# A change to a kernel

A Trainium2 kernel in raw Bass. Each change is traced through the code before it is run; then its result is given, and at the end why.

## The inputs

From the reference program:

~~~python
kernel_name = 'mk_perceiver_d2_seqx_r8_040a48'
~~~

The reference program's inputs, by name, type and shape:

~~~text
x: float32 [16, 64, 128]
ctx_1024: float32 [16, 1601, 128]
L0_xattn_wq: float32 [128, 128]
L0_xattn_bq: float32 [128]
L0_xattn_wk: float32 [128, 128]
L0_xattn_bk: float32 [128]
L0_xattn_wv: float32 [128, 128]
L0_xattn_bv: float32 [128]
L0_xattn_wo: float32 [128, 128]
L0_xattn_bo: float32 [128]
L0_attn_W_KQV: float32 [384, 128]
L0_attn_W_O: float32 [128, 128]
L0_ffn_router_w: float32 [8, 128]
L0_ffn_w1: float32 [128, 1024]
L0_ffn_w2: float32 [1024, 128]
L1_xattn_ln1_w: float32 [128]
L1_xattn_ln1_b: float32 [128]
L1_xattn_ln2_w: float32 [128]
L1_xattn_ln2_b: float32 [128]
L1_xattn_Wq: float32 [128, 1024]
L1_xattn_Wkv: float32 [128, 2048]
L1_xattn_Wo: float32 [1024, 128]
L1_attn_time_decay: float32 [16, 1]
L1_attn_time_first: float32 [16, 1]
L1_attn_time_mix: float32 [1, 1, 128]
L1_attn_Wk: float32 [128, 128]
L1_attn_Wv: float32 [128, 128]
L1_attn_Wr: float32 [128, 128]
L1_attn_Wo: float32 [128, 128]
L1_ffn_w1: float32 [128, 512]
L1_ffn_b1: float32 [512]
L1_ffn_w2: float32 [512, 128]
L1_ffn_b2: float32 [128]
~~~

## The kernel

This version passes the check below. Parts that the changes do not touch are left out, as marked.

~~~python
import math
from contextlib import ExitStack
import concourse.bass as bass
from concourse import mybir
ALU = mybir.AluOpType
ACT = mybir.ActivationFunctionType
AX_X = mybir.AxisListType.X
F32 = mybir.dt.float32
F32R = mybir.dt.float32r
U32 = mybir.dt.uint32
P = 128
D = 128
BATCH, SEQ, CTX = 16, 64, 1601
TOKENS = BATCH * SEQ
TOK_TILES = TOKENS // P
HEADS = 16
PAIRS = HEADS // 2
QUAD = 4
QUADS = PAIRS // QUAD
FULL = CTX // P
TAIL = CTX - FULL * P
BANK = 512
CHUNKS = 4
BODIES = BATCH // 2
SLOTS = 2 * PAIRS
# ... lines 26 to 48 left out
def number_jobs(jobs, n_before):
    table = {}
    for kind in ("first", "mid", "last"):
        found, n = {}, 0
        for s in range(SLOTS):
            m, slot = divmod(s, PAIRS)
# ... lines 55 to 71 left out
def attend(nc, g, lay, ctx):
# ... lines 73 to 130 left out
    def _(pool):
# ... lines 132 to 140 left out
        def body(k, kind):
            for m in range(2):
                if not (kind == "first" and m == 0):
                    make_diag(4 * k + 2 * m - 1, own.number_after(k, kind, PAIRS * m - 3, "a"))
                if not (kind == "last" and m == 1):
                    lay.pool_prepare(pool, k, kind, m)
                make_diag(4 * k + 2 * m, None if kind == "first" and m == 0 else own.number_after(k, kind, PAIRS * m + 1, "a"))
# ... lines 148 to 154 left out
        make_diag(2 * BATCH - 1, own.number_after(BODIES - 1, "last", 13, "a"))
    @block.tensor
    def _(pe):
# ... lines 158 to 174 left out
        def weigh_values(k, i, part):
            e, q = DUOS * k + i, 4 * k + i // 2
            m, u = quad_of(i // 2)
            if part == 0:
# ... lines 179 to 183 left out
            last = lay.pe_values(pe, m, i % 2, range(7 * part, 7 * part + 7))
            last.then_inc(pv_done, 1)
        def body(k, kind):
            for s in range(SLOTS):
                m, n = divmod(s, PAIRS)
                u, j = divmod(n, QUAD)
# ... lines 190 to 207 left out
                i, part = ((s - 3) // 2, 0) if s % 2 else ((s - 4) // 2, 1)
                if not (kind == "first" and i < 0):
                    weigh_values(k, i, part)
# ... lines 211 to 222 left out
        pe.wait_ge(exp_done, BATCH * PAIRS * 2)
# ... lines 224 to 232 left out
    def _(act):
# ... lines 234 to 241 left out
        def at(k, kind, s, pos):
            if (s, pos) in table[kind]:
                what, n = table[kind][s, pos]
                take(what, base(kind, k) + n, (s // PAIRS + 1) % 2, 4 * k + (s - 5) // QUAD)
# ... lines 246 to 284 left out
        take(("norm",), base("last", BODIES - 1) + len(table["last"]), 0, 2 * BATCH - 1)
    @block.vector
    def _(dve):
# ... lines 288 to 290 left out
        def low_halves(k, s, c):
# ... lines 292 to 294 left out
            if c < 3:
                part = (slice(None), slice(4 * c, 4 * c + 4), slice(P * j, P * j + P))
                last = nc.vector.tensor_tensor(p_lo[u][part], turn_ps[c % 2][:].rearrange("p (t q) -> p t q", t=4), p_hi[u][part].bitcast(F32), ALU.subtract)
            else:
                part = (slice(0, TAIL), slice(12, 14), slice(P * j, P * j + P))
                last = nc.vector.tensor_tensor(p_lo[u][part], turn_ps[1][0:TAIL, 0:2 * P].rearrange("p (t q) -> p t q", t=2),
                                               p_hi[u][part].bitcast(F32), ALU.subtract)
# ... lines 302 to 355 left out
        denominators(2 * BATCH - 1, 1)
# ... lines 357 to 359 left out
OCTETS = 2 * BATCH
# ... lines 361 to 369 left out
def job_at(n, s):
# ... lines 371 to 377 left out
    return (what, c, b) if b < BATCH else None
# ... lines 379 to 381 left out
def max_units_at(n, s):
    if n == 0 and s <= 3:
        return [("max", 1, i) for i in range(4 * s, min(4 * s + 4, UNITS))]
    octet, at = divmod(STEPS * n + s + 3, STEPS)
# ... lines 386 to 401 left out
def cross_attention_0(nc, g, dram):
# ... lines 403 to 409 left out
    with ExitStack() as ctx:
# ... lines 411 to 432 left out
        val = [sb(f"val{m}", [P, TILES_A, PAIRS, V_COLS]) for m in range(2)]
# ... lines 434 to 477 left out
        def octet_of(n):
            b, u = divmod(n, QUADS)
# ... lines 480 to 489 left out
        def _(sp):
# ... lines 491 to 495 left out
            def stack_part(b, group, i):
                part = (k_hi, k_lo, k_hi)[i]
                sp.dma_start(stack[32 * i:32 * i + 32, b % 2, group, 0:CTX].bitcast(F32), part[32 * group:32 * group + 32, :].bitcast(F32)).then_inc(stacked[group // 2], 16)
# ... lines 499 to 530 left out
            for b in range(BATCH):
                if b + 1 < BATCH:
# ... lines 533 to 550 left out
        def _(pool):
# ... lines 552 to 590 left out
            for n in range(OCTETS):
                if n % 2 == 0 and n // 2 + 2 < BATCH:
# ... lines 593 to 600 left out
        def _(pe):
# ... lines 602 to 615 left out
            def side_product(side):
# ... lines 617 to 637 left out
                elif what == "shift":
# ... lines 639 to 644 left out
            def weigh_values(t):
                n, s = divmod(t, STEPS)
# ... lines 647 to 657 left out
            def scratch_job(job):
# ... lines 659 to 671 left out
                elif what == "k":
# ... lines 673 to 681 left out
                elif what == "q":
# ... lines 683 to 753 left out
            for n in range(OCTETS):
                for s in range(STEPS):
# ... lines 756 to 760 left out
                    elif s % 2 == 0 and s:
# ... lines 762 to 769 left out
        def _(act):
# ... lines 771 to 781 left out
            def take(job):
# ... lines 783 to 788 left out
                elif what == "k":
# ... lines 790 to 793 left out
                elif what == "q":
                    act.wait_ge(q_split, GROUPS + c - 1)
                    nc.scalar.activation(q_raw[c % 2][:], scratch[0:ONES_AT], ACT.Identity, bias=bqs[:, c:c + 1], scale=SCALE).then_inc(job_taken, 1)
                else:
                    n, rows = (4, P) if c < 3 else (1, TAIL)
                    nc.scalar.activation(val[b % 2][0:rows, 4 * c:4 * c + n, :, 0:16],
                                         scratch[0:rows, 0:n * D].rearrange("p (t j r) -> p t j r", t=n, j=PAIRS), ACT.Copy).then_inc(job_taken, 1)
# ... lines 801 to 826 left out
            for c in range(CHUNKS):
                n, rows = (4, P) if c < 3 else (1, TAIL)
                act.wait_ge(first_values, c + 1)
                nc.scalar.activation(val[0][0:rows, 4 * c:4 * c + n, :, 0:16],
                                     value_bank(c)[0:rows, 0:n * D].rearrange("p (t j r) -> p t j r", t=n, j=PAIRS), ACT.Copy).then_inc(first_taken, 1)
# ... lines 832 to 845 left out
        def _(dve):
            def take_side(side):
# ... lines 848 to 867 left out
                elif what == "shift":
# ... lines 869 to 986 left out
    f.stats, f.mean_var = sb("ctx_stats", [P, FULL + 1, 6]), sb("ctx_mean_var", [P, FULL + 1, 2])
# ... lines 988 to 1006 left out
def load_fold_weights(sp, g, dram, loaded):
    sp.dma_start(g.fold_raw[:, 0:PAIRS, :], dram.L1_xattn_Wq.rearrange("d (n k) -> d n k", k=P)).then_inc(loaded, 16)
    for i in range(2):
        blocks = slice(i * PAIRS, i * PAIRS + PAIRS)
        sp.dma_start(g.fold_raw[:, PAIRS:3 * PAIRS, :][:, blocks, :],
                     dram.L1_xattn_Wkv.rearrange("d (n k) -> d n k", k=P)[:, blocks, :]).then_inc(loaded, 16)
    sp.dma_start(g.fold_raw[:, 3 * PAIRS:4 * PAIRS, :], dram.L1_xattn_Wo.rearrange("(n k) d -> k n d", k=P)).then_inc(loaded, 16)
# ... lines 1014 to 1031 left out
def rest_of_layer_0(nc, g, dram):
    SCALE = E0 ** -0.5
    LAST = TOK_TILES + 2
    HALF = EXPERTS // 2
    with ExitStack() as ctx:
# ... lines 1037 to 1052 left out
        prob_t = sb("prob_t", [P, PAIRS, P])
        rden, attn = sb("rden", [P, PAIRS, 2]), sb("attn", [P, PAIRS, 16])
# ... lines 1055 to 1062 left out
        fold_t = sb("fold_t", [P, 3 * PAIRS, P])
# ... lines 1064 to 1096 left out
        TURNED = 3 * PAIRS
        GROUPS = TURNED // 4
        f_turned, f_made = sem("f_turned"), sem("f_made")
        c_loaded, c_pads, c_half, c_stat, c_aggr, c_eps, c_next = (sem(n) for n in ("c_loaded", "c_pads", "c_half", "c_stat", "c_aggr", "c_eps", "c_next"))
# ... lines 1101 to 1103 left out
        first, LAT = g.first, FULL + 1
# ... lines 1105 to 1134 left out
        def _(pool):
# ... lines 1136 to 1190 left out
            for t in range(LAST + 1):
# ... lines 1192 to 1221 left out
                elif t == 2:
                    centred_context()
                elif t == 3:
                    weighted_context(0)
                    weighted_context(1)
                elif t == 4:
                    split_first_queries()
                    weighted_context(2)
                elif t == 5:
                    weighted_context(3)
                    high_values()
                elif t == 6:
                    low_values()
        @block.tensor
        def _(pe):
            def turn(out, rows):
                return nc.tensor.transpose(out, rows, ident)
            def queries(e, part, bank):
                for i in range(4):
                    mm = nc.tensor.matmul(bank[:, P * i:P * i + P], g.qk[:, 4 * part + i, :], lat_t[:], start=True, stop=True)
# ... lines 1242 to 1249 left out
            def project(a):
                if a:
                    pe.wait_ge(v_bd_done, a)
                for i in range(2 * QUADS):
                    u, part = divmod(i, 2)
                    mm = nc.tensor.matmul(x1_ps, g.act_t[:, u, part, P * a:P * a + P], g.wo_half[:, u, part],
# ... lines 1256 to 1263 left out
            def fold(i):
# ... lines 1265 to 1270 left out
                for n in range(2):
                    m = 2 * (i // 2) + n
                    nc.tensor.matmul(h_ps[:, i % 2, P * n:P * n + P], fold_t[half, m, :], fold_t[half, PAIRS + m, :], start=True, stop=True)
                    last = nc.tensor.matmul(h_ps[:, i % 2, 2 * P + P * n:3 * P + P * n], fold_t[half, 2 * PAIRS + m, :],
# ... lines 1275 to 1279 left out
            for t in range(LAST + 1):
# ... lines 1281 to 1298 left out
                if e is not None:
                    pe.wait_ge(lat_copied, e + 1)
                    for part in range(2):
                        if c is not None:
                            pe.wait_ge(relu_done, 2 * c + part + 1)
                        else:
                            pe.wait_ge(q_copied, 4 * e)
                        queries(e, part, h_ps[:, part])
# ... lines 1307 to 1340 left out
                if b is not None:
# ... lines 1342 to 1344 left out
                    for i in range(PAIRS):
                        if i % 4 == 0:
                            pe.wait_ge(p_copied, 2 * b + i // 4 + 1)
                        group, pair = divmod(i, 2)
# ... lines 1349 to 1351 left out
                if c is not None:
                    for i in range(EXPERTS):
                        bank, at = divmod(i, HALF)
# ... lines 1355 to 1396 left out
                if e is not None:
                    for part in range(2):
                        if c is not None:
                            pe.wait_ge(mixed, EXPERTS * c + HALF * part + HALF)
                        else:
                            pe.wait_ge(q_copied, 4 * e + part + 1)
                        queries(e, 2 + part, h_ps[:, part])
# ... lines 1404 to 1422 left out
        def _(sc_e):
            def copy(out, in_, done, **kw):
                nc.scalar.activation(out, in_, ACT.Copy, **kw).then_inc(done, 1)
            def take_queries(e, part, bank):
                sc_e.wait_ge(q_made, 4 * e + part + 1)
                copy(q_out[e % 2][:, :, 4 * part:4 * part + 4, :], bank.rearrange("p (h b q) -> p b h q", h=4, b=2), q_copied, scale=SEQ ** -0.5)
# ... lines 1429 to 1444 left out
            for t in range(LAST + 1):
# ... lines 1446 to 1474 left out
                if e is not None:
# ... lines 1476 to 1479 left out
                    for part in range(2):
                        take_queries(e, part, h_ps[:, part])
# ... lines 1482 to 1487 left out
                if c is not None:
                    for i in range(2):
                        sc_e.wait_ge(relu_done, 2 * c + i + 1)
                        part = act[:, HALF * i:HALF * i + HALF, :]
                        nc.scalar.activation(part, part, ACT.Square).then_inc(act_done, 1)
# ... lines 1493 to 1499 left out
                if e is not None:
                    for part in range(2):
                        take_queries(e, 2 + part, h_ps[:, part])
# ... lines 1503 to 1516 left out
        def _(dve):
# ... lines 1518 to 1520 left out
            def statistics(i, n, rows, gain, floor):
                nc.vector.bn_stats(stats[i][:], rows).then_inc(stat_done[i], 1)
                dve.wait_ge(stat_done[i], n + 1)
                nc.vector.bn_aggr(mean_var[i][:], stats[i][:]).then_inc(aggr_done[i], 1)
                dve.wait_ge(aggr_done[i], n + 1)
                ts(eps[i][:], mean_var[i][:, 1:2], gain, floor, ALU.mult, ALU.add).then_inc(eps_done[i], 1)
# ... lines 1527 to 1560 left out
            def input_statistics(a):
                dve.wait_ge(x1_done, a + 1)
                statistics(0, a, x1[a % 2][:], 1.0, LN_EPS)
# ... lines 1564 to 1574 left out
            for t in range(LAST + 1):
# ... lines 1576 to 1646 left out
                if b is not None:
# ... lines 1648 to 1654 left out
                    for i in range(2):
# ... lines 1656 to 1658 left out
                        tt(attn[rows].rearrange("p m (h n) -> p m h n", h=2), pv[:, :, 0:16].rearrange("p m (h n) -> p m h n", h=2),
                           rden[rows].unsqueeze(3).broadcast_to([SEQ, PAIRS, 2, E0]), ALU.mult).then_inc(attn_done, 1)
                if c is not None:
                    for i in range(EXPERTS):
                        bank, at = divmod(i, HALF)
# ... lines 1664 to 1672 left out
                    statistics(2, c, g.x_tok[:, c, :], 1.0 + LN_EPS, LN_EPS * LN_EPS)
                if b is not None:
# ... lines 1675 to 1677 left out
                    statistics(1, b, x2[b % 2][:], 1.0, LN_EPS)
# ... lines 1679 to 1701 left out
    last = GROUPS - 1
# ... lines 1703 to 1711 left out
        unmix, decay, first, tiny = sb("unmix", [P, 1]), sb("decay", [P, 1]), sb("first", [P, 1]), sb("tiny", [P, 1])
# ... lines 1713 to 2011 left out
def cross_attention_1(nc, g, dram):
# ... lines 2013 to 2020 left out
    with ExitStack() as ctx:
# ... lines 2022 to 2107 left out
        def pool_prepare(pool, k, kind, m):
            b = 2 * k + m + 1
            first = kind == "first" and m == 0
            if not first:
                pool.wait_ge(lay.own.scores_ready, (b - 1) * PAIRS * CHUNKS)
# ... lines 2113 to 2131 left out
                                               g.consts[0:rows, C_IDENT:C_IDENT + rows])
                return last
            pe.wait_ge(own.pv_taken, 4 * k)
            for h in range(HEADS):
                last = nc.tensor.matmul(own.scratch[:, 0:D], t.u_t[:, h], g.wvo[:, h, :], start=(h == 0), stop=(h == HEADS - 1))
            return last
        def pe_operands_ready(pe, k, kind, m, u):
            if u == 0 and not (kind == "first" and m == 0):
                pe.wait_ge(t.q_split, 2 * (2 * k + m))
                pe.wait_ge(lay.own.scratch_free, lay.own.number_after(k, kind, PAIRS * m - 2, "b"))
        def pe_values_ready(pe, b):
            if b:
                pe.wait_ge(t.v_split, CHUNKS * b)
        lay.pe_values_ready = pe_values_ready
        def pe_values(pe, m, u, tiles):
            for i in tiles:
                rows = lay.tiles[i][0] if i < LAT else TAIL
                out, v_hi, v_lo = lay.own.pv_ps[:, DUO * P * u:DUO * P * u + DUO * P], t.v_hi[m][0:rows, i, :], t.v_lo[m][0:rows, i, :]
                nc.tensor.matmul(out, v_lo, lay.own.p_hi[u][0:rows, i, :], start=(i == 0), stop=False)
                nc.tensor.matmul(out, v_hi, lay.own.p_hi[u][0:rows, i, :], start=False, stop=False)
                last = nc.tensor.matmul(out, v_hi, lay.own.p_lo[u][0:rows, i, :], start=False, stop=(i == LAT))
            return last
        lay.pe_start, lay.pe_job = pe_start, pe_job
        def split_diag(pool, q, rden, ident, diag_done):
            wait_apart(pool, lay.own.rden_done, q + 1, t.pool_waits)
            nc.gpsimd.tensor_copy(t.rden_hi[:], rden[:]).then_inc(t.rden_split, 1)
            pool.wait_ge(t.rden_split, 2 * q + 1)
            nc.gpsimd.tensor_tensor(t.rden_lo[:], rden[:], t.rden_hi[:].bitcast(F32), ALU.subtract).then_inc(t.rden_split, 1)
            pool.wait_ge(t.rden_split, 2 * q + 2)
            for out, part in ((t.diag_hi, t.rden_hi[:].bitcast(F32)), (t.diag_lo, t.rden_lo[:])):
                last = nc.gpsimd.tensor_tensor(out[:], ident.unsqueeze(1).broadcast_to([P, QUAD, P]),
                                               part.unsqueeze(2).broadcast_to([P, QUAD, P]), ALU.mult)
            last.then_inc(diag_done, 1)
        def pe_norm(pe, diag):
            nc.tensor.matmul(lay.own.scratch[:], t.ones_r[:], t.diag_hi[:].rearrange("p j q -> p (j q)"), start=True, stop=False)
            return nc.tensor.matmul(lay.own.scratch[:], t.ones_r[:], t.diag_lo[:].rearrange("p j q -> p (j q)"), start=False, stop=True)
        lay.pe_norm, lay.split_diag = pe_norm, split_diag
        lay.pe_operands_ready, lay.pe_values = pe_operands_ready, pe_values
        def score_passes(m, u, j):
            cols = slice(P * (QUAD * u + j), P * (QUAD * u + j) + P)
            return [(t.q_hi[m][:, cols], t.x_hi[m]), (t.q_hi[m][:, cols], t.x_lo[m]), (t.q_lo[m][:, cols], t.x_hi[m])]
        lay.score_passes = score_passes
        def act_take(act, what, m):
            if what[0] == "x_t":
                cols = quad_chunk(what[1], KEYS)
                nc.scalar.activation(t.x_hi[m][:, cols], lay.own.scratch[:, 0:cols.stop - cols.start], ACT.Copy).then_inc(lay.own.half_taken, 1)
        lay.act_start, lay.act_take = (lambda act: None), act_take
        def x_low(dve, c, b, m):
            cols = quad_chunk(c, KEYS)
            dve.wait_ge(lay.own.half_taken, CHUNKS * (b - 1) + c + 1)
            nc.vector.tensor_tensor(t.x_lo[m][:, cols], lay.own.scratch[:, 0:cols.stop - cols.start], t.x_hi[m][:, cols].bitcast(F32),
                                    ALU.subtract).then_inc(lay.own.scratch_free, 1)
        def add_output(dve, tile):
            row = g.x_tok[:, bass.ds(tile, 1), :].rearrange("p o d -> p (o d)")
            nc.vector.tensor_tensor(row, lay.own.scratch[:, 0:D], row, ALU.add).then_inc(lay.own.scratch_free, 1)
        def dve_take(dve, entry, base, k, kind, s):
            what, n = entry
            if what[0] == "x_t":
                x_low(dve, what[1], 2 * k + s // PAIRS + 1, (s // PAIRS + 1) % 2)
            elif what[0] == "out":
                dve.wait_ge(lay.own.scratch_ready, base + n + 1)
                add_output(dve, k - 1)
        def statistics(dve, b, i):
            if i == 0 and b > 1:
                dve.wait_ge(t.ctx_loaded, (b - 1) * 32)
            rows = lay.tiles[i][0]
            nc.vector.bn_stats(t.stats[0:rows, i, :], t.ctx[0:rows, i, :]).then_inc(t.stat, 1)
        def means(dve, b, tiles):
            wait_apart(dve, t.stat, (FULL + 1) * (b - 1) + tiles[-1] + 1, t.waits)
            for i in tiles:
                rows = lay.tiles[i][0]
                nc.vector.bn_aggr(t.mean_var[0:rows, i, :], t.stats[0:rows, i, :]).then_inc(t.aggr, 1)
            if tiles[-1] == FULL:
                dve.wait_ge(t.aggr, (FULL + 1) * b)
                if b > 1:
                    dve.wait_ge(t.xn_done, CHUNKS * (b - 1))
                nc.vector.tensor_scalar(t.rstd[:], t.mean_var[:, :, 1], LN_EPS, None, ALU.add).then_inc(t.eps, 1)
                nc.vector.tensor_scalar(t.shift[:], t.mean_var[:, :, 0], -1.0, None, ALU.mult).then_inc(t.eps, 1)
        def dve_start(dve):
            for v in (t.x_hi[1], t.x_lo[1]):
# ... lines 2212 to 2228 stand in the diff
            if i == 0 and not (isinstance(k, int) and k == 0):
                dve.wait_ge(own.scratch_ready, own.number_after(k, "mid" if not isinstance(k, int) else "last", 5, "a"))
            nc.vector.tensor_tensor(t.u_t[:, 8 * u:8 * u + 8, m, :], own.pv_ps[:].rearrange("p (h q) -> p h q", h=8),
                                    own.norm[:].rearrange("p (h q) -> p h q", h=8), ALU.mult).then_inc(own.pv_taken, 1)
        def dve_end(dve):
            own = lay.own
            n = own.base("last", BODIES - 1) + len(own.table["last"]) + 2
            dve.wait_ge(own.scratch_ready, n)
            add_output(dve, BODIES - 1)
        lay.dve_start, lay.dve_take, lay.dve_finish, lay.dve_extra, lay.dve_end = dve_start, dve_take, dve_finish, dve_extra, dve_end
        lay.dve_between = dve_between
        attend(nc, g, lay, ctx)
def constant_columns():
    import numpy as np
    p = np.arange(P)
    c = np.zeros((P, C_END), np.float32)
    c[:, C_IDENT:C_IDENT + P] = np.eye(P)
    r = np.arange(32)
    c[:, C_PAIRROWS:C_PAIRROWS + 32] = (p[:, None] // SEQ == r[None] // E0) & (r[None] < 2 * E0)
    c[:, C_HEADROWS:C_HEADROWS + 8] = (p[:, None] % 64) // E0 == np.arange(8)[None]
    c[:, C_CAUSAL:C_CAUSAL + SEQ] = np.where(np.arange(SEQ)[None] <= p[:, None] % SEQ, 0.0, -1e30)
    freq = (1.0 / 10000.0 ** (np.arange(0, E0, 2, dtype=np.float32) / E0)).astype(np.float32)
    angle = np.arange(SEQ, dtype=np.float32)[None] * freq[(p % E0) // 2][:, None]
    c[:, C_COS:C_COS + SEQ] = np.cos(angle)
    c[:, C_SIN:C_SIN + SEQ] = np.sin(angle) * np.where(p % 2 == 0, -1.0, 1.0)[:, None]
    c[:, C_IOTA:C_IOTA + 8] = np.arange(8)[None]
    c[:, C_SEQSTART:C_SEQSTART + SEQ + 1] = (np.arange(SEQ + 1) > 0)[None]
    c[:, C_QUADROWS:C_QUADROWS + 4] = p[:, None] % 32 // E0 == np.arange(4)[None]
    c[:, C_GROUPROWS:C_GROUPROWS + 4] = p[:, None] // 32 == np.arange(4)[None]
    c[:, C_DENROW:C_DENROW + P] = p[:, None] == p[None] // 32 * 32 + 2 * E0
    c[:, C_HALFROWS:C_HALFROWS + 2] = p[:, None] % 32 // E0 == np.arange(2)[None]
    return c
def build(nc, tensors, consts, out):
    dram = Named()
    dram.x, dram.ctx, dram.consts = tensors["x"], tensors["ctx_1024"], consts
    dram.L0_xattn_wq, dram.L0_xattn_bq, dram.L0_xattn_wk, dram.L0_xattn_bk = (
        tensors["L0_xattn_wq"], tensors["L0_xattn_bq"], tensors["L0_xattn_wk"], tensors["L0_xattn_bk"])
    dram.L0_xattn_wv, dram.L0_xattn_bv, dram.L0_xattn_wo, dram.L0_xattn_bo = (
        tensors["L0_xattn_wv"], tensors["L0_xattn_bv"], tensors["L0_xattn_wo"], tensors["L0_xattn_bo"])
    dram.L0_attn_W_KQV, dram.L0_attn_W_O = (
        tensors["L0_attn_W_KQV"], tensors["L0_attn_W_O"])
    dram.L0_ffn_router_w, dram.L0_ffn_w1, dram.L0_ffn_w2 = (
        tensors["L0_ffn_router_w"], tensors["L0_ffn_w1"], tensors["L0_ffn_w2"])
    dram.L1_xattn_ln1_w, dram.L1_xattn_ln1_b, dram.L1_xattn_ln2_w, dram.L1_xattn_ln2_b = (
        tensors["L1_xattn_ln1_w"], tensors["L1_xattn_ln1_b"], tensors["L1_xattn_ln2_w"], tensors["L1_xattn_ln2_b"])
    dram.L1_xattn_Wq, dram.L1_xattn_Wkv, dram.L1_xattn_Wo = (
        tensors["L1_xattn_Wq"], tensors["L1_xattn_Wkv"], tensors["L1_xattn_Wo"])
    dram.L1_attn_time_decay, dram.L1_attn_time_first, dram.L1_attn_time_mix, dram.L1_attn_Wk = (
        tensors["L1_attn_time_decay"], tensors["L1_attn_time_first"], tensors["L1_attn_time_mix"], tensors["L1_attn_Wk"])
    dram.L1_attn_Wv, dram.L1_attn_Wr, dram.L1_attn_Wo = (
        tensors["L1_attn_Wv"], tensors["L1_attn_Wr"], tensors["L1_attn_Wo"])
    dram.L1_ffn_w1, dram.L1_ffn_b1, dram.L1_ffn_w2, dram.L1_ffn_b2 = (
        tensors["L1_ffn_w1"], tensors["L1_ffn_b1"], tensors["L1_ffn_w2"], tensors["L1_ffn_b2"])
    dram.q1 = nc.dram_tensor("absorbed_queries", (BATCH, P, HEADS * SEQ), F32, kind="Internal").ap()
    with ExitStack() as kept:
        def sb(name, shape, dt=F32):
            return kept.enter_context(nc.sbuf_tensor(name, shape, dt))
        g = Named()
        g.x_tok = sb("x_tok", [P, TOK_TILES, D])
        g.consts = sb("consts", [P, C_END])
        with ExitStack() as until_mixed:
            with ExitStack() as layer_0:
                def sb_0(name, shape):
                    return layer_0.enter_context(nc.sbuf_tensor(name, shape, F32, side="right"))
                g.act_t = sb_0("act_t", [P, QUADS, 2, TOKENS])
                g.wo_half = sb_0("wo_half", [P, QUADS, 2, D])
                g.rest_0 = rest_0_buffers(sb_0)
                g.fold_raw = sb_0("fold_raw", [P, 4 * PAIRS, P])
                cross_attention_0(nc, g, dram)
                g.lat_rows = sb("lat_rows", [SEQ, BATCH, D])
                g.wvo = sb("wvo", [P, HEADS, D])
                g.rest_1 = rest_1_buffers(sb)
                g.first = first_batch_buffers(lambda n, shape, dt=F32: until_mixed.enter_context(nc.sbuf_tensor(n, shape, dt)))
                g.qk = sb_0("qk", [P, HEADS, D])
                rest_of_layer_0(nc, g, dram)
            cross_attention_1(nc, g, dram)
        rest_of_layer_1(nc, g, dram, out)
_OUT = ((BATCH, SEQ, D), "float32")
def kernel(**inputs):
    import numpy as _np
# ... lines 2309 to 2324 left out
~~~

## The check

Each version is built for the chip and then run in the instruction-level simulator with its race detector on. The run must end, and the outputs must be finite and agree with the reference within bounds. A version can fail by a data race, a semaphore race, a deadlock, NaN or inf, wrong values, a read of memory that it has not written, or a refusal by the build. The simulator fills memory that was never written with NaN and refuses most reads of bytes that still belong to an earlier tile.

## Change 1, to the kernel above

~~~diff
--- before.py
+++ after.py
@@ -2212,17 +2212,24 @@
                 nc.vector.memset(v[:, KEYS:KEYS + 1].bitcast(U32), 0).then_inc(t.pads_set, 1)
             for v in (t.v_hi[1], t.v_lo[1]):
                 nc.vector.memset(v[SEQ:TAIL, LAT, :].bitcast(U32), 0).then_inc(t.pads_set, 1)
+        def statistics_at(k, kind, s):
+            m, n = divmod(s, PAIRS)
+            b = 2 * k + m + 1
+            if n == PAIRS - 1:
+                parts = [(b + 1, 0)]
+            elif n == 0:
+                parts = ([(b, 0)] if kind == "first" and m == 0 else []) + [(b, 1)]
+            else:
+                parts = [(b, 2)] if n == 1 else []
+            return [(b, part) for b, part in parts if b < BATCH]
         def dve_between(dve, k, kind, s, c):
-            m, n = divmod(s, PAIRS)
-            if n < 3 and not (kind == "last" and m == 1):
-                statistics(dve, 2 * k + m + 1, 4 * n + c)
+            for b, part in statistics_at(k, kind, s):
+                statistics(dve, b, 4 * part + c)
         def dve_extra(dve, k, kind, s):
-            m, n = divmod(s, PAIRS)
-            if n < 3 and not (kind == "last" and m == 1):
-                b = 2 * k + m + 1
-                for i in range(4 * n + 3, 4 * n + 4 + n // 2):
+            for b, part in statistics_at(k, kind, s):
+                for i in range(4 * part + 3, 4 * part + 4 + part // 2):
                     statistics(dve, b, i)
-                means(dve, b, list(range(4 * n, 4 * n + 4 + n // 2)))
+                means(dve, b, list(range(4 * part, 4 * part + 4 + part // 2)))
         def dve_finish(dve, q, i, k):
             own = lay.own
             m, u = i // QUADS % 2, i % QUADS
~~~

### Trace

1. The diff, hunk by hunk.
 - New `statistics_at(k, kind, s)` maps a slot to a list of (batch, part). Part 0 moves to slot n = 7 of the preceding half, part 1 to n = 0, part 2 to n = 1. In the first half of the first body, n = 0 holds both part 0 and part 1.
 - `dve_between` loops over that list and calls `statistics(dve, b, 4 * part + c)`. This touches `t.ctx`, `t.stats`, `t.stat` and the wait on `t.ctx_loaded`.
 - `dve_extra` loops over the same list, doing the remaining `statistics` and then `means`. This touches `t.stats`, `t.mean_var`, `t.aggr`, `t.rstd`, `t.shift` and `t.eps`.

2. Coverage of batches and parts.
 - First body, k = 0: s = 0 gives (1,0),(1,1); s = 1 gives (1,2); s = 7 gives (2,0); s = 8 gives (2,1); s = 9 gives (2,2); s = 15 gives (3,0).
 - Middle body, k = 3: s = 0 gives (7,1); s = 1 (7,2); s = 7 (8,0); s = 8 (8,1); s = 9 (8,2); s = 15 (9,0). Batch 7 part 0 came from k = 2, s = 15, where b + 1 = 7.
 - Last body, k = 7: s = 0 gives (15,1), s = 1 (15,2). At s = 7 batch 16 is dropped, and s = 8, 9 and 15 are dropped too.
 - Batches 1 to 15 each receive parts 0, 1 and 2 once, in ascending order. The old guard `not (kind == "last" and m == 1)` is replaced by `b < BATCH`, with equal effect.

3. Does `b < BATCH` work when k is a loop value in the middle body? `isinstance(k, int)` in `dve_finish` suggests that k may be symbolic. The passing code already tests `b > 1` in Python on the same kind of value. If middle k runs 1 to 6, the largest b + 1 is 15, so a truthy comparison object gives the right list. The class of k is not printed, so no fault is claimed.

4. Tile indices. `dve_extra` covers `range(4 * part + 3, 4 * part + 4 + part // 2)`: tile 3 for part 0, tile 7 for part 1, tiles 11 and 12 for part 2. `dve_between` must therefore supply c = 0, 1, 2, since otherwise the passing code would miss or repeat tiles. Thirteen `t.stat` increments per batch remain.

5. The semaphore count against the new issue order. The writer is `nc.vector.bn_stats(t.stats[0:rows, i, :], ...).then_inc(t.stat, 1)`. The reader side is `wait_apart(dve, t.stat, (FULL + 1) * (b - 1) + tiles[-1] + 1, t.waits)` followed by `bn_aggr` for each tile of the part. The threshold treats the count as a tile number: it is right only if tiles 0 to `tiles[-1]` are the first ones issued for the batch.
 - Old order at s = 0 for batch 1: tiles 0, 1, 2, then 3; the wait is for 4. All four writers are covered exactly.
 - New order at s = 0: for c = 0, tiles 0 and 4; for c = 1, tiles 1 and 5; for c = 2, tiles 2 and 6. `dve_extra` then begins with part 0: tile 3, then the wait.
 - Increments by ordinal: 1st tile 0, 2nd tile 4, 3rd tile 1, 4th tile 5, 5th tile 2, 6th tile 6, 7th tile 3.
 - The wait is for 13*0 + 3 + 1 = 4. It is met once tile 5's `bn_stats` completes, while tiles 2, 6 and 3 may still be in flight.

6. Does something else order tile 3's write before its `bn_aggr`? In program order: `bn_stats` tile 3, wait for 4, `bn_aggr` tiles 0, 1, 2, 3. The aggregates increment `t.aggr`, but the next wait on it is only under `if tiles[-1] == FULL`, in part 2. `statistics` waits on `t.ctx_loaded` only for i = 0 with b > 1. The helper `wait_apart` is not printed, but its argument is 4.
 The Trainium skill's VectorE page says that the pipeline DRAIN is not a data-visibility fence and that a read-after-write on the same engine is not made safe by it; a semaphore is needed. It also reports that one intervening op removed the stale read in measurement. For tile 3, aggregates 0 to 2 stand between, so real values may well be right, but no completion wait covers the pair. The read of `t.stats[:, 3, :]` is thus unordered with its write, and tile 2's pair is likewise not covered by the count of 4.

7. Part 1 in the same slot: tile 7 is the 8th increment and the wait is for 8. All are then covered. Part 2 at s = 1: tiles 8 to 12 and a wait for 13, which is exact.

8. Later slots. At s = 7 batch 2 part 0 stands alone: tiles 0 to 3 are increments 14 to 17, and the wait is for 13 + 4 = 17. Exact again. The interleaving occurs only at k = 0, s = 0.

9. Does the earlier `ctx_loaded` wait deadlock? At s = 7 of the first body, b = 2 waits for 32. The load that refills `t.ctx` for batch 2 must follow the consumers of batch 1's contents; their inputs `t.eps` come from s = 1, well ahead. The SP code and the pool's reads of `t.ctx` are left out. `pe_operands_ready` for the next half wants scratch number up to slot -2, that is slot 6 "b". No cycle appears in printed lines, though it cannot be fully closed.

10. `t.mean_var` reuse. Part 0 of batch b + 1 overwrites tiles 0 to 3 at slot 7. The printed readers of the old values are the two `tensor_scalar` ops at slot 1 on the same engine. `t.rstd` and `t.shift` are still written only with part 2, after `dve.wait_ge(t.xn_done, CHUNKS * (b - 1))`. Early writes do not touch those two buffers.

11. Weighing. Coverage, tile numbers, the later counts and the final batch all hold. The fault is at the first slot, where two parts are interleaved by c while the `t.stat` threshold still assumes ascending tiles. It is certain in the instruction stream, independent of other engines, and comes before the possible `ctx_loaded` stall at slot 7. The race detector should report `bn_aggr` reading `t.stats` of tile 2 or 3 against its unfinished `bn_stats`. The forecast is a data race; a deadlock at the moved load wait is the smaller alternative.

Verdict before the run: it fails with a data race (chance of passing: 12 in 100).

### Result

The version failed with a data race.

~~~text
RaceCondition: Single-core race (core 0)
READ(ctx_stats) without proper synchronization with prior op WRITE(ctx_stats) which is DVE instruction #1053, but this READ is only synchronized with DVE instructions through #1052.
Prior Instruction I-21558 : DVE BNStats out=[dt.float32@ctx_stats_set+12:[[78, 128], [1, 6]]] in=[dt.float32@ctx_rows_set+256:[[1664, 128], [1, 128]]]  update:S[c_stat]++1
Current Instruction I-21565 : DVE BNStatsAggregate out=[dt.float32@ctx_mean_var_set+4:[[26, 128], [1, 2]]] in=[dt.float32@ctx_stats_set+12:[[78, 128], [1, 6]]]  update:S[c_aggr]++1
~~~

## Trying a fix

Step 5 found it. In `ctx_stats+12` and `ctx_mean_var+4` the offsets are tile 2, the fifth `c_stat` increment. The wait for 4 covers only tiles 0, 4, 1, 5. Tile 2's `bn_stats` is #1053; coverage ends at #1052. One wait can cover both interleaved parts.

~~~diff
--- before.py
+++ after.py
@@ -2227,8 +2227,11 @@
                 statistics(dve, b, 4 * part + c)
         def dve_extra(dve, k, kind, s):
+            tiles = []
             for b, part in statistics_at(k, kind, s):
                 for i in range(4 * part + 3, 4 * part + 4 + part // 2):
                     statistics(dve, b, i)
-                means(dve, b, list(range(4 * part, 4 * part + 4 + part // 2)))
+                tiles += list(range(4 * part, 4 * part + 4 + part // 2))
+            if tiles:
+                means(dve, b, tiles)
         def dve_finish(dve, q, i, k):
             own = lay.own
~~~

At the first slot tiles 3 and 7 are now issued before one `means` over tiles 0 to 7, whose wait is for 8, exactly the increments issued. Every other slot has one part and keeps its count. `wait_apart` is called once less, which matters only if its left-out body counts calls. The larger risk is hidden behind the first fault: the earlier `ctx_loaded` wait at slot 7 may stall against left-out loads. A pass is more likely than not. Chance of passing: 73 in 100.

The patched version passed the check.

The run confirms that one wait for 8 covers both parts' writers; the `ctx_loaded` stall did not appear, and the version was not run on a chip. It is a cure that keeps the change whole. Tiles 0 to 3 now wait for tile 7 in the first slot. Another way, not run, is to let `statistics_at` give the first half of the first body parts 0, 1 and 2 at n = 0, 1 and 2, as before the change. "Every other slot has one part" is false: slots with n from 2 to 6 have none, hence `if tiles:`.

## Why change 1 failed

Where one in-order engine's compute instructions make all the increments, a wait on a counting semaphore covers them in issue order. A threshold made from a tile number therefore holds only while the tiles up to that number are the first ones issued for the batch, in whatever order among themselves. Before the change each slot held at most one part. The race message bears this out. The skill's measurement that one intervening DVE op removes the stale read leaves chip harm unclear (not run): tiles 6 and 3 and two aggregates intervene before tile 2's.

The trace in hindsight. Step 5 decided it. Step 6 dwelt on tile 3, but the first uncovered read is tile 2's, which it also named as not covered and step 11 kept. The class of k in step 3, the `ctx_loaded` wait in step 9 and the `t.mean_var` reuse in step 10 rested wholly or partly on left-out lines. The patched version keeps part 0 at slot 7, so its pass settles those doubts for the check, and the deadlock of step 11 did not occur there. It settles nothing about the chip.

To carry over. When a change moves or interleaves producers that share one counting semaphore, list the increments in issue order and check that each wait's threshold still covers every tile read after it, above all in a first slot that takes two parts at once.
